# A change to a kernel

A Trainium2 kernel in raw Bass for eight cores. Each change is traced through the code before it is run; then its result is given, and at the end why.

## The inputs

From the reference program:

~~~python
kernel_name = 'mk_decoder_preln_d1_seqx_r4_006ba0'
~~~

The reference program's inputs, by name, type and shape, before any split over the cores:

~~~text
x: float32 [32, 128, 512]
ctx_512: float32 [32, 128, 128]
L0_attn_W_in: float32 [512, 1536]
L0_attn_b_in: float32 [1536]
L0_attn_W_out: float32 [512, 512]
L0_attn_b_out: float32 [512]
L0_attn_gamma: float32 [512]
L0_attn_beta: float32 [512]
L0_ffn_W_r: float32 [8, 512]
L0_ffn_b_r: float32 [8]
L0_ffn_W1: float32 [2048, 512]
L0_ffn_b1: float32 [2048]
L0_ffn_W2: float32 [512, 2048]
L0_ffn_b2: float32 [512]
L0_ffn_A1: float32 [8, 8, 512]
L0_ffn_B1: float32 [8, 2048, 8]
L0_ffn_A2: float32 [8, 8, 2048]
L0_ffn_B2: float32 [8, 512, 8]
~~~

## The kernel

This version passes the check below. Parts that the changes do not touch are left out, as marked.

~~~python
from contextlib import ExitStack
import numpy as np
import concourse.bass as bass
from concourse import mybir
F32 = mybir.dt.float32
F16 = mybir.dt.float16
ALU = mybir.AluOpType
ACT = mybir.ActivationFunctionType
AX = mybir.AxisListType
NCORES = 8
P = 128
BATCH, S, D = 32, 128, 512
ROWS = BATCH // NCORES
GB = 2
NG = ROWS // GB
T = GB * S
KC = D // P
F = 2048
FC = F // P
NH, KVH, DH = 32, 8, 16
HPG = NH // KVH
PAIRS = NH // 2
SLOT = 64
NE, R = 8, 8
ER = NE * R
# ... lines 26 to 33 left out
SW = 2.0 ** 10
# ... lines 35 to 38 left out
RING = 8
# ... lines 40 to 42 left out
    def __init__(self, sem, per_group, by=1):
        self.sem, self.per_group, self.by = sem, per_group, by
    def count(self, g, k=None):
        k = self.per_group if k is None else k
        return g * (self.per_group * self.by) + k * self.by
class Chain:
    def __init__(self, eng, sig):
        self.eng, self.sig, self.g, self.n = eng, sig, 0, 0
# ... lines 51 to 55 left out
    def link(self, instruction):
        self.step(instruction)
        self.eng.wait_ge(self.sig.sem, self.sig.count(self.g, self.n))
    def end(self):
        assert self.n == self.sig.per_group, (self.sig.sem, self.n)
def build(nc, x_d, keys_d, ctx_d, kconst_d, w_in_d, cols_d, b_kv_d, w_out_d, b_out_d,
          a1r_d, b_r_d, w1t_d, w2t_d, b2_d, b1t_d, a2t_d, b2t_d, rope_d, kd_d, out_d):
    ctx = ExitStack()
    with ctx:
        def sb(name, shape, dt=F32):
            return ctx.enter_context(nc.sbuf_tensor(name, shape, dt))
        def sem(name):
            return ctx.enter_context(nc.semaphore(name))
        def sig(name, per_group, by=1):
            return Signal(sem(name), per_group, by)
# ... lines 71 to 77 left out
        a2 = sb("a2", [P, FC, 2, ER], F16)
        lb1h = sb("lb1h", [P, F], F16)
        lb1l = sb("lb1l", [P, F], F16)
        lb2h = sb("lb2h", [P, D], F16)
        lb2l = sb("lb2l", [P, D], F16)
# ... lines 83 to 90 left out
        cos, sin = rope[:, 0, :], rope[:, 1, :]
        idf = sb("idf", [P, P])
        idb = sb("idb", [P, P], F16)
# ... lines 94 to 99 left out
        def part_b(i, n=1):
            return region_b[:, i:i + n, :].rearrange("p a n -> p (a n)")
        X = sb("X", [P, NG, GB, D])
# ... lines 103 to 117 left out
        ffn_scratch = sb("ffn_scratch", [P, 1536])
        rot = [[t.rearrange("p (i h n) -> p i h n", i=2, h=2) for t in (part_b(7), r1)] for r1 in (ffn_scratch[:, 0:1024], part_b(4))]
        EX = sb("EX", [P, 2, HPG * P])
        prs = [t.bitcast(F16).rearrange("p (b h n) -> p b h n", b=GB, h=2)
               for t in (EX[:, :, :].rearrange("p b n -> p (b n)"), part_b(5))]
# ... lines 123 to 127 left out
        QA0 = sb("QA0", [P, GB, KC, S])
        QA = [QA0, part_b(6).rearrange("p (b k t) -> p b k t", b=GB, k=KC)]
        qas0 = sb("qas0", [P, 2, KC, T], F16)
        qas = [qas0, halves(part_b(1))]
# ... lines 132 to 138 stand in the diff
        QxT = [[pairs(KV0[:, 0, :, :].rearrange("p h n -> p (h n)")), pairs(t)]
               for t in (ffn_scratch[:, 0:1024], part_b(6))]
        ex = [EX[:, 0, :], EX[:, 1, :], *(Q2[:, i, :] for i in range(2)),
              KV0[:, 1, 0, :], ffn_scratch[:, 1024:1536], *(part_b(4)[:, i * D:(i + 1) * D] for i in range(2))]
        OT = [qas0[:, i].rearrange("p k t -> p (k t)").bitcast(F32) for i in range(2)]
        keys = part_b(6)[:, 0:ROWS * S].rearrange("p (r t) -> p r t", r=ROWS)
        khl = part_b(6)[:, ROWS * S:].bitcast(F16).rearrange("p (a r t) -> p a r t", a=2, r=ROWS)
        kx = sb("kx", [P, GB, KVH, 2, P], F16)
        vst = KV0[:, 1, 0, 0:GB * P].rearrange("p (b n) -> p b n", b=GB)
        vf = sb("vf", [P, GB, KVH, 2 * DH])
        Qx0 = sb("Qx0", [P, NH, SLOT], F16)
        Qx = [Qx0[:, :, :], XN[:, :, :].rearrange("p b n -> p (b n)").bitcast(F16).rearrange("p (h e) -> p h e", h=NH)]
# ... lines 151 to 156 left out
        lg = sb("lg", [P, GB, NE])
        top = sb("top", [P, 5, GB])
        sel = sb("sel", [P, 8, GB, NE])
# ... lines 160 to 163 left out
        both = sb("both", [P, GB])
        routing = sb("routing", [P, 6 * GB * P // 2])
        zf = routing[:, 0:2 * GB * ER].rearrange("p (b k e) -> p b k e", b=GB, k=2)
        zz = routing[:, 2 * GB * ER:4 * GB * ER].bitcast(F16).rearrange("p (b k h e) -> p b k h e", b=GB, k=2, h=2)
        drho = routing[:, 4 * GB * ER:4 * GB * ER + GB * P].rearrange("p (b n) -> p b n", b=GB)
# ... lines 169 to 179 stand in the diff
        stages += [(i, 2 * D, D) for i in range(KC)]
        stages += [(0, 0, KC * U1W), (0, KC * U1W, D), (0, KC * U1W + D, FC * ER)]
        stages += [(i, 0, 2048) for i in range(KC)]
        banks = [ctx.enter_context(nc.psum_tensor(f"bank{i}", [P, 512], F32)) for i in range(8)]
# ... lines 184 to 190 stand in the diff
        A_B = [AB[3], UB]
        O_B = [AB[0], UB]
        Y_B = [[AB[4], AB[3]], [FB[0], FB[1]]]
# ... lines 194 to 225 left out
        rot_done = [sig(f"kv_of_row{b}_rotated", 1) for b in range(GB)]
# ... lines 227 to 283 left out
        pool_x = sig("pool_step_x", 2 * GB)
        f1_ps = sig("hidden1_in_psum", FC)
        h1_rdy = sig("hidden1_ready", FC)
# ... lines 287 to 307 stand in the diff
        pieces = []
        for k in range(KC):
            pieces.append(([((0, P), w_in_v[:, k, D:])], (2 * D,), w_in[:, 0, k, D:], w_in[:, 1, k, D:], SW))
        for k in range(KC):
            pieces.append(([((0, P), w_in_v[:, k, 0:D])], (D,), w_in[:, 0, k, 0:D], w_in[:, 1, k, 0:D], SW))
        pieces.append(([((0, P), w_out_d.rearrange("(k p) n -> p k n", p=P))], (KC, D), w_out[:, 0], w_out[:, 1], SW))
        pieces.append(([((0, P), a1r_d.rearrange("(k p) n -> p k n", p=P))], (KC, U1W), a1r[:, :, 0, :], a1r[:, :, 1, :], SW))
        pieces.append(([((0, ER), b2t_d), ((ER, P), b2t_d)], (D,), lb2h[:, :], lb2l[:, :], LORA_SCALE * SW))
        pieces.append(([((0, P), a2t_d.rearrange("(c p) n -> p c n", p=P))], (FC, ER), a2[:, :, 0, :], a2[:, :, 1, :], SW))
        pieces.append(([((0, ER), b1t_d), ((ER, P), b1t_d)], (F,), lb1h[:, :], lb1l[:, :], LORA_SCALE * SW))
        for k in range(KC):
            pieces.append(([((0, P), w1_v[:, k, :])], (F,), w1[:, 0, k, :], w1[:, 1, k, :], SW))
# ... lines 320 to 326 left out
        def staged(i, rows=P):
            shape = pieces[i][1]
            place, first, _ = stages[slot_of[i]]
# ... lines 330 to 333 left out
        def split_before(i):
            place, first, n = stages[slot_of[i]]
# ... lines 336 to 345 left out
        def _(sp):
            def load_piece(i):
                if i >= BEFORE_W2:
                    sp.wait_ge(x1_rdy.sem, x1_rdy.count(NG - 1))
                if split_before(i):
                    wait_split(sp, split_before(i))
                for (r0, r1), src in pieces[i][0]:
                    sp.dma_start(staged(i)[r0:r1], src).then_inc(s_stage[slot_of[i]], 16)
            def spread_keys(g):
                for a in range(2):
                    for i, part in enumerate((0, 0, 1)):
                        at = a * SLOT + i * DH
                        sp.dma_start(kx[at:at + DH, :, :, a, :],
                                     kd_d[part, g * GB:(g + 1) * GB].rearrange("b (g d) t -> d b g t", d=DH)).then_inc(kx_in.sem, 16)
            def store_max(g, b):
                sp.wait_ge(mT_rdy.sem, mT_rdy.count(g, b + 1))
                for a in range(2):
                    for i in range(2):
                        at = a * SLOT + 3 * DH + i
                        sp.dma_start(QxT[g][b][at:at + 1, :, :], mT[a * PAIRS:(a + 1) * PAIRS, b, i, :]).then_inc(mT_in[b].sem, 16)
            sp.dma_start(cols[:, :], cols_d).then_inc(s_cols, 16)
            sp.dma_start(X[:, 0, :, :], x_d[0:GB].rearrange("b s d -> s b d")).then_inc(x_in[0], 16)
            for i in range(KC):
                load_piece(i)
            sp.dma_start(X[:, 1, :, :], x_d[GB:2 * GB].rearrange("b s d -> s b d")).then_inc(x_in[1], 16)
            sp.dma_start(bkv[:, :], b_kv_d.partition_broadcast(P)).then_inc(s_bkv, 16)
            for i in range(KC, W_OUT):
                load_piece(i)
            sp.dma_start(rope[:, :, :], rope_d).then_inc(s_rope, 16)
            load_piece(W_OUT)
            sp.dma_start(keys[:, :, :], keys_d.rearrange("b n t -> n b t")).then_inc(s_kc, 16)
            sp.dma_start(bout[:, :], b_out_d.partition_broadcast(P)).then_inc(s_rows, 16)
            sp.dma_start(b2b[:, :], b2_d.partition_broadcast(P)).then_inc(s_rows, 16)
            sp.dma_start(brb[:, :], b_r_d.partition_broadcast(P)).then_inc(s_rows, 16)
            for i in range(W_OUT + 1, W_OUT + 6):
                load_piece(i)
            sp.wait_ge(s_khi, 1)
            sp.wait_ge(s_klo, 1)
            sp.dma_start(kd_d.rearrange("a b n t -> n a b t"), khl[:, :, :, :]).then_inc(s_kd, 16)
            sp.wait_ge(s_const, N_CONST)
            for a in range(2):
                at = a * SLOT + 3 * DH
                sp.dma_start(kx[at:at + DH, :, :, a, :], kconst_d).then_inc(s_kconst, 16)
            sp.wait_ge(s_kd, 16)
            spread_keys(0)
            sp.wait_ge(pr_hi.sem, pr_hi.count(0))
            sp.wait_ge(pr_lo.sem, pr_lo.count(0))
            sp.dma_start(vst, ctx_d[0:GB].rearrange("b t n -> t b n")).then_inc(v_in.sem, 16)
            load_piece(W_OUT + 6)
            store_max(0, 0)
# ... lines 396 to 401 stand in the diff
            sp.dma_start(vst, ctx_d[GB:2 * GB].rearrange("b t n -> t b n")).then_inc(v_in.sem, 16)
            for i in range(BEFORE_W2, n_pieces):
                load_piece(i)
            for b in range(GB):
                store_max(1, b)
            for g in range(NG):
                for b in range(GB):
                    sp.wait_ge(out_rdy.sem, out_rdy.count(g, b + 1))
                    sp.dma_start(out_d[g * GB + b], OUT[:, b, :]).then_inc(out_st.sem, 16)
            sp.wait_ge(out_st.sem, out_st.count(NG - 1))
        @block.gpsimd
        def _(pool):
            for i, v in enumerate((EPS, -0.5, -1.0, SA)):
                pool.memset(small[:, i, :], v).then_inc(s_pconst, 1)
            pool.memset(idf[:, :], 0.0).then_inc(s_pconst, 1)
            pool.memset(idb[:, :], 0.0).then_inc(s_pconst, 1)
# ... lines 418 to 435 left out
            def norm_scales(g):
# ... lines 437 to 447 left out
                pool.tensor_tensor(n[:, 6, :], n[:, 0, :], ones[:, 0:GB], ALU.add).then_inc(base1.sem, 1)
                n1.end()
            def add_bout(g, b):
                pool.wait_ge(base_rdy.sem, base_rdy.count(g, b + 1))
                pool.tensor_tensor(X[:, g, b, :], X[:, g, b, :], bout[:, :], ALU.add).then_inc(bo_added.sem, 1)
# ... lines 453 to 462 left out
            def rotate_sum(g, b):
# ... lines 464 to 466 left out
                pool.tensor_tensor(kv, by_cos, by_sin, ALU.add).then_inc(rot_done[b].sem, 1)
                pool.wait_ge(rot_done[b].sem, rot_done[b].count(g))
                pool.tensor_tensor(KV[g][:, b, 0, :], KV[g][:, b, 0, :], KV[g][:, b, 1, :], ALU.mult).then_inc(pr_rdy[b].sem, 1)
            def token_weights(g, b):
                w = wn[:, g, b:b + 1]
                pool.wait_ge(norms.sem, norms.count(g, 2 * (b + 1)))
                l1.link(pool.tensor_tensor(w, ss[:, g, b, 0:1], ss[:, g, b, 1:2], ALU.mult))
                l1.link(pool.tensor_tensor(w, w, small[:, 1, 0:1], ALU.pow))
                pool.tensor_tensor(w, w, small[:, 3, 0:1], ALU.mult).then_inc(wn_rdy.sem, 1)
            def query_norm(g, b):
                pool.wait_ge(stats2.sem, stats2.count(g, b + 1))
                rsqrt(xc, nrm[:, g, 8, b:b + 1], mv[:, g, 1, b, 1:2], nrm[:, g, 7, b:b + 1]).then_inc(norm2.sem, 1)
# ... lines 479 to 490 stand in the diff
            pool.wait_ge(s_rope, 16)
            l1.begin(0)
# ... lines 493 to 519 left out
            ffn_norm(0, 0)
            ffn_norm(0, 1)
            xc.end()
# ... lines 523 to 535 stand in the diff
            act.activation(ones16[:, :], ones[:, 0:1], ACT.Copy).then_inc(s_ones16, 1)
            def scale_weights(i):
                act.wait_ge(s_stage[slot_of[i]], stage_count(i))
                act.activation(staged(i), staged(i), ACT.Copy, scale=pieces[i][4]).then_inc(s_scaled, 1)
            def high_weights(i):
# ... lines 541 to 544 left out
                act.activation(pieces[i][2], staged(i), ACT.Copy, scale=1.0 if i in POOL_PIECES else pieces[i][4]).then_inc(s_hi, 1)
            def scale_xn(g, b):
                act.wait_ge(xnT_ps.sem, xnT_ps.count(g, b + 1))
                for k in range(KC):
                    cs = slice(k * P, (k + 1) * P)
                    last = act.activation(xn1[g][:, b, cs], TURN_B[g][b][:, cs], ACT.Identity, scale=gamma[:, k:k + 1], bias=beta[:, k:k + 1])
                last.then_inc(xg_rdy.sem, 1)
            def make_base(g):
                act.wait_ge(base1.sem, base1.count(g))
                act.wait_ge(pool_n1.sem, pool_n1.count(g))
                for b in range(GB):
                    act.wait_ge(xn_rdy.sem, xn_rdy.count(g, b + 1))
                    act.activation(X[:, g, b, :], X[:, g, b, :], ACT.Identity, scale=nrm[:, g, 6, b:b + 1], bias=nrm[:, g, 5, b:b + 1]).then_inc(base_rdy.sem, 1)
            def high_xn(g, b):
                act.wait_ge(xg_rdy.sem, xg_rdy.count(g, b + 1))
                act.activation(xnT[g][:, 0, :, b * S:(b + 1) * S], xn1[g][:, b, :].rearrange("p (k t) -> p k t", k=KC), ACT.Copy, scale=SX).then_inc(xn_hi.sem, 1)
# ... lines 561 to 565 left out
            def high_product(g, b):
                act.wait_ge(pr_rdy[b].sem, pr_rdy[b].count(g))
                act.wait_ge(wn_rdy.sem, wn_rdy.count(g, b + 1))
                act.activation(prs[g][:, b, 0, :], KV[g][:, b, 0, :], ACT.Copy, scale=wn[:, g, b:b + 1]).then_inc(pr_hi.sem, 1)
            def scale_q(g, b):
                act.wait_ge(a_rdy.sem, a_rdy.count(g, b + 1))
                act.wait_ge(q_ps.sem, q_ps.count(g))
                for c in range(KC):
                    src = Q_B[g][c // 2][:, (c % 2) * T + b * S:(c % 2) * T + (b + 1) * S]
                    act.activation(QA[g][:, b, c, :], src, ACT.Identity,
                                   scale=acol[:, g, b, c:c + 1], bias=bqa[:, g, b, c:c + 1]).then_inc(qa_rdy.sem, 1)
            def high_keys():
                act.wait_ge(s_kc, 16)
                act.activation(khl[:, 0], keys[:, :, :], ACT.Copy, scale=SQ).then_inc(s_khi, 1)
            def high_values(g, b):
# ... lines 581 to 583 left out
                act.activation(vf[:, b, :, 0:DH], vst[:, b, :].rearrange("p (g e) -> p g e", g=KVH), ACT.Copy).then_inc(v_rdy.sem, 1)
            def high_query(g, b):
# ... lines 586 to 589 left out
                act.activation(Qx[b].rearrange("p h (s e) -> p h s e", e=DH)[:, :, 0:3:2, :],
                               Q2[:, b, :].rearrange("p (h e) -> p h e", h=NH).unsqueeze(2).to_broadcast([P, NH, 2, DH]), ACT.Copy, scale=SQ).then_inc(qx_hi.sem, 1)
            def second_queries(g, b):
                act.wait_ge(qxT_ps.sem, qxT_ps.count(g, 2 * b + 2))
                src = AB[2][:, :].bitcast(F16).rearrange("p (q t) -> p q t", t=P)
                act.activation(QxT[g][b][:, PAIRS // 2:, :], src, ACT.Copy).then_inc(qxT_b.sem, 1)
            def exps(g, b, u):
# ... lines 597 to 604 left out
                act.activation(ex[n % RING], AB[1 + u % 2][:, :], ACT.Exp, scale=SCORE_SCALE / (SQ * SQ), bias=lnsa[:, :]).then_inc(ex_rdy.sem, 1)
            def copy_values(g, b, h):
# ... lines 607 to 609 left out
                act.activation(OT[h], AB[3 + h][:, :], ACT.Copy).then_inc(ot_rdy.sem, 1)
            def high_h3(g, b):
                act.wait_ge(h3T_ps.sem, h3T_ps.count(g, b + 1))
                act.activation(h3T[:, 0, :, b * S:(b + 1) * S], AB[b][:, :].rearrange("p (k t) -> p k t", k=KC), ACT.Copy, scale=SX).then_inc(h3_hi.sem, 1)
            def router_exps(g):
                act.wait_ge(top_rdy.sem, top_rdy.count(g))
                for b in range(GB):
                    act.activation(sel[:, 7, b, :], lg[:, b, :], ACT.Exp, bias=top[:, 1, b:b + 1], accum_out=sume[:, b:b + 1]).then_inc(rho_rdy.sem, 1)
                    act.activation(rho[:, b:b + 1], top[:, 2, b:b + 1], ACT.Exp, bias=top[:, 1, b:b + 1]).then_inc(rho_rdy.sem, 1)
            def gelu(g, c, out, product, done, read):
                act.wait_ge(product.sem, product.count(g, c + 1))
                if c >= 2:
# ... lines 622 to 631 stand in the diff
            high_weights(1)
            act.wait_ge(s_cols, 16)
            scale_xn(0, 0)
# ... lines 635 to 725 left out
        def _(dve):
# ... lines 727 to 732 left out
            for e in range(NE):
                dve.memset(descend[:, e:e + 1], float(NE - e)).then_inc(s_const, 1)
            dve.wait_ge(s_cols, 16)
            dve.wait_ge(s_const, N_CONST)
            l1, xc, ff, turned = Chain(dve, dve_l1), Chain(dve, dve_x), Chain(dve, dve_ff), Chain(dve, dve_rot)
            def low_weights(i, part=0, parts=1):
                loads, shape, hi, lo, scale = pieces[i]
# ... lines 740 to 745 left out
            def low_keys():
                dve.wait_ge(s_khi, 1)
                dve.scalar_tensor_tensor(khl[:, 1], keys[:, :, :], SQ, khl[:, 0], ALU.mult, ALU.subtract).then_inc(s_klo, 1)
# ... lines 749 to 756 left out
            def norm_x(g):
                dve.wait_ge(norm1.sem, norm1.count(g))
                for b in range(GB):
                    dve.tensor_scalar(xn1[g][:, b, :], X[:, g, b, :], mv[:, g, 0, b, 0:1], nrm[:, g, 4, b:b + 1], ALU.subtract, ALU.mult).then_inc(xn_rdy.sem, 1)
            def low_xn(g, b):
                dve.wait_ge(xn_hi.sem, xn_hi.count(g, b + 1))
                bs = slice(b * S, (b + 1) * S)
                dve.scalar_tensor_tensor(xnT[g][:, 1, :, bs], xn1[g][:, b, :].rearrange("p (k t) -> p k t", k=KC), SX, xnT[g][:, 0, :, bs], ALU.mult, ALU.subtract).then_inc(xn_lo.sem, 1)
            def bias_kv(g, b):
                dve.wait_ge(s_bkv, 16)
                dve.wait_ge(kv_ps.sem, kv_ps.count(g, b + 1))
                for h in range(2):
                    dve.scalar_tensor_tensor(KV[g][:, b, h, :], KV_B[g][b][h][:, :], 1.0 / (SX * SW), bkv[:, h * D:(h + 1) * D], ALU.mult, ALU.add).then_inc(kv_rdy.sem, 1)
            def rotate(g, b):
# ... lines 771 to 781 left out
                dve.tensor_tensor(kv, by_cos, by_sin, ALU.add).then_inc(rot_done[b].sem, 1)
                dve.wait_ge(rot_done[b].sem, rot_done[b].count(g))
                dve.tensor_tensor(KV[g][:, b, 0, :], KV[g][:, b, 0, :], KV[g][:, b, 1, :], ALU.mult).then_inc(pr_rdy[b].sem, 1)
            def low_product(g, b):
                dve.wait_ge(pr_hi.sem, pr_hi.count(g, b + 1))
                dve.scalar_tensor_tensor(prs[g][:, b, 1, :], KV[g][:, b, 0, :], wn[:, g, b:b + 1], prs[g][:, b, 0, :], ALU.mult, ALU.subtract).then_inc(pr_lo.sem, 1)
# ... lines 788 to 793 left out
            def split_qa(g, b):
                bs = slice(b * S, (b + 1) * S)
                dve.wait_ge(qa_rdy.sem, qa_rdy.count(g, KC * (b + 1)))
                dve.tensor_copy(qas[g][:, 0, :, bs], QA[g][:, b]).then_inc(qa_hi.sem, 1)
                dve.wait_ge(qa_hi.sem, qa_hi.count(g, b + 1))
                dve.tensor_tensor(qas[g][:, 1, :, bs], QA[g][:, b], qas[g][:, 0, :, bs], ALU.subtract).then_inc(qa_lo.sem, 1)
            def make_x1(g, b):
                dve.wait_ge(y_ps.sem, y_ps.count(g, b + 1))
                dve.wait_ge(bo_added.sem, bo_added.count(g, b + 1))
                dve.scalar_tensor_tensor(X[:, g, b, :], Y_B[g][b][:, :], 1.0 / (SQ * SW), X[:, g, b, :], ALU.mult, ALU.add).then_inc(x1_rdy.sem, 1)
# ... lines 804 to 806 left out
            def make_query(g, b):
                dve.wait_ge(norm2.sem, norm2.count(g, b + 1))
                dve.tensor_scalar(Q2[:, b, :], X[:, g, b, :], mv[:, g, 1, b, 0:1], nrm[:, g, 8, b:b + 1], ALU.subtract, ALU.mult).then_inc(q2_rdy.sem, 1)
            def low_query(g, b):
# ... lines 811 to 816 left out
                dve.scalar_tensor_tensor(Qx[b][:, :, DH:2 * DH], Q2[:, b, :].rearrange("p (h e) -> p h e", h=NH), SQ, Qx[b][:, :, 0:DH], ALU.mult, ALU.subtract).then_inc(qx_lo.sem, 1)
            def first_queries(g, b):
                dve.wait_ge(qxT_ps.sem, qxT_ps.count(g, 2 * b + 1))
                src = AB[1][:, :].bitcast(F16).rearrange("p (q t) -> p q t", t=P)
                dve.tensor_copy(QxT[g][b][:, 0:PAIRS // 2, :], src).then_inc(qxT_a.sem, 1)
            def take_max(g, b, u):
                dve.wait_ge(sc_ps.sem, sc_ps.count(g, KVH * b + u + 1))
                dve.tensor_reduce(negm[:, b, :, 2 * u:2 * u + 2].rearrange("p a q -> p q a"), AB[3 + u % 2][:, :].rearrange("p (q a t) -> p q a t", q=2, a=2),
                                  AX.X, ALU.max, negate=True).then_inc(max_done.sem, 1)
            def split_max(g, b):
# ... lines 827 to 829 left out
                dve.scalar_tensor_tensor(mT[:, b, 1, :], rows, 1.0 / SM, mT[:, b, 0, :], ALU.mult, ALU.subtract).then_inc(mT_rdy.sem, 1)
            def divide_values(g, b, h):
# ... lines 832 to 835 left out
                dve.tensor_tensor(ON[:, h, :].rearrange("t (p g e) -> t p g e", p=HPG, g=HPG), acc[:, :, :, 0:DH],
                                  sums.to_broadcast([P, HPG, HPG, DH]), ALU.mult).then_inc(on_rdy.sem, 1)
            def add_attention(g, b, h):
                dve.wait_ge(on_rdy.sem, on_rdy.count(g, 2 * b + h + 1))
                half = slice(h * D // 2, (h + 1) * D // 2)
                dve.tensor_tensor(X[:, g, b, half], X[:, g, b, half], ON[:, h, :], ALU.add).then_inc(x2_rdy.sem, 1)
# ... lines 842 to 844 left out
            def make_h3(g, b):
                dve.wait_ge(norm3.sem, norm3.count(g, b + 1))
                dve.tensor_scalar(XN[:, b, :], X[:, g, b, :], mv[:, g, 2, b, 0:1], nrm[:, g, 9, b:b + 1], ALU.subtract, ALU.mult).then_inc(h3_rdy.sem, 1)
            def low_h3(g, b):
                dve.wait_ge(h3_hi.sem, h3_hi.count(g, b + 1))
                bs = slice(b * S, (b + 1) * S)
                dve.scalar_tensor_tensor(h3T[:, 1, :, bs], AB[b][:, :].rearrange("p (k t) -> p k t", k=KC), SX, h3T[:, 0, :, bs], ALU.mult, ALU.subtract).then_inc(h3_lo.sem, 1)
# ... lines 852 to 861 left out
            def rank(g):
# ... lines 863 to 865 left out
                first_of(lg[:, :, :], top[:, 0, :], sel[:, 2])
                xc.link(dve.scalar_tensor_tensor(sel[:, 3], sel[:, 2], -HUGE, lg[:, :, :], ALU.mult, ALU.add))
                dve.tensor_reduce(top[:, 2, :].unsqueeze(2), sel[:, 3], AX.X, ALU.max).then_inc(top_rdy.sem, 1)
            def route(g):
                dve.wait_ge(top_rdy.sem, top_rdy.count(g))
                first_of(sel[:, 3], top[:, 2, :], sel[:, 4])
                u1 = rt[:, :, 0:ER].rearrange("p b (e r) -> p b e r", r=R)
                def masked(k, m):
                    return dve.tensor_tensor(zf[:, :, k, :].rearrange("p b (e r) -> p b e r", r=R), u1,
                                             sel[:, m].unsqueeze(3).to_broadcast([P, GB, NE, R]), ALU.mult)
                xc.step(masked(0, 2))
                xc.link(dve.tensor_tensor(sel[:, 5], sel[:, 4], sel[:, 2], ALU.subtract))
                xc.link(masked(1, 5))
# ... lines 879 to 884 stand in the diff
            def finish_routing(g):
                dve.wait_ge(zT_ps.sem, zT_ps.count(g))
                dve.tensor_copy(zT[:, :, :], AB[0][:, 0:T].bitcast(F16).rearrange("p (k t) -> p k t", k=2)).then_inc(zT_rdy.sem, 1)
# ... lines 888 to 893 stand in the diff
                ff.link(dve.reciprocal(w1st[:, :], sume[:, :]))
                ff.link(dve.tensor_tensor(both[:, :], rho1[:, :], w1st[:, :], ALU.mult))
                ff.link(dve.tensor_scalar(w1st[:, :], w1st[:, :], 1.0 / (SH * SW), None, ALU.mult))
            def weigh_hidden(g, c):
# ... lines 898 to 905 stand in the diff
                if c >= 2:
                    dve.wait_ge(hs_lo.sem, hs_lo.count(g, c - 1))
                dve.scalar_tensor_tensor(HS[:, s, :], H1[:, s, :], SH, T2[:, s, :], ALU.mult, ALU.add).then_inc(hs_rdy.sem, 1)
            def low_sum(g, c):
                dve.wait_ge(hs_hi.sem, hs_hi.count(g, c + 1))
# ... lines 911 to 931 stand in the diff
                dve.wait_ge(yf_ps.sem, yf_ps.count(g, b + 1))
                dve.wait_ge(b2_added.sem, b2_added.count(g, b + 1))
                dve.scalar_tensor_tensor(OUT[:, b, :], bank[:, :], w1st[:, b:b + 1], X[:, g, b, :], ALU.mult, ALU.add).then_inc(out_rdy.sem, 1)
# ... lines 935 to 1048 left out
            for c in range(FC + 2):
# ... lines 1050 to 1052 left out
                    first_queries(1, c // 2 - 1)
                if c in (10, 14):
                    split_max(1, c // 4 - 2)
# ... lines 1056 to 1061 stand in the diff
                    weigh_hidden(0, c - 1)
                if c in W2_LOW:
                    i, half = divmod(W2_LOW.index(c), 2)
                    low_weights(BEFORE_W2 + i, half, 2)
                if c == FC + 1:
                    for b in range(GB):
                        add_b2(0, b)
# ... lines 1069 to 1076 stand in the diff
                    end_row(1, 0, 1)
                    stats_x2(1, 0)
                if n == 13:
# ... lines 1080 to 1093 left out
            xc.end()
            ff.end()
            finish_routing(1)
# ... lines 1097 to 1102 stand in the diff
                    weigh_hidden(1, c - 1)
# ... lines 1104 to 1110 stand in the diff
        @block.tensor
        def _(pe):
            AHEAD = 3
            LAG = 4
            PASSES = ((0, 0), (0, 1), (1, 0))
            mm = pe.matmul
            def keep_warm(bank, count):
                for _ in range(count):
                    mm(bank[:, 0:P], idb[:, :], idb[:, :], start=True, stop=True)
            def turn(src, b, bank, src_count, done):
                pe.wait_ge(*src_count)
                for k in range(KC):
                    last = pe.transpose(bank[:, k * P:(k + 1) * P], src[:, b, k * P:(k + 1) * P], idf[:, :])
                last.then_inc(done.sem, 1)
# ... lines 1125 to 1134 left out
            def project_kv(g, b, half):
# ... lines 1136 to 1142 left out
                bs = slice(b * S, (b + 1) * S)
                for k in range(2 * half, 2 * half + 2):
                    if g == 0:
                        wait_split(pe, k + 1)
                    for xp in range(2):
                        for h in range(2):
                            for wp in range(2 - xp):
                                last = mm(out[h][:, :], xnT[g][:, xp, k, bs], w_in[:, wp, k, (1 + h) * D:(2 + h) * D],
                                          start=(k == 0 and xp == 0 and wp == 0), stop=(k == KC - 1 and xp == 1),
                                          skip_group_check=True)
                if half == 1:
                    last.then_inc(kv_ps.sem, 1)
            def project_q(g, c):
# ... lines 1156 to 1160 left out
                for k in range(KC):
                    for xp, wp in PASSES:
                        last = mm(Q_B[g][c // 2][:, (c % 2) * T:(c % 2 + 1) * T], w_in[:, wp, k, c * P:(c + 1) * P], xnT[g][:, xp, k, :],
                                  start=(k == 0 and (xp, wp) == PASSES[0]), stop=(k == KC - 1 and (xp, wp) == PASSES[-1]))
                if c % 2 == 1:
                    last.then_inc(q_ps.sem, 1)
            def sum_tokens(g, b):
# ... lines 1168 to 1173 left out
                for c in range(KC):
                    col = b * KC + c
                    for part in range(2):
                        last = mm(A_B[g][:, col:col + 1], prs[g][:, b, part, c * P:(c + 1) * P], ones16[:, :], start=(part == 0), stop=(part == 1))
                last.then_inc(a_ps.sem, 1)
            def project_y(g, b, chunks):
# ... lines 1180 to 1188 left out
                for c in chunks:
                    for xp, wp in PASSES:
                        last = mm(Y_B[g][b][:, :], qas[g][:, xp, c, b * S:(b + 1) * S], w_out[:, wp, c, :],
                                  start=(c == 0 and (xp, wp) == PASSES[0]), stop=(c == KC - 1 and (xp, wp) == PASSES[-1]))
                if chunks[-1] == KC - 1:
                    last.then_inc(y_ps.sem, 1)
            def turn_queries(g, b):
# ... lines 1196 to 1204 left out
                for q in range(PAIRS):
                    dst = AB[1 + q // 8][:, :].bitcast(F16)[:, (q % 8) * P:(q % 8 + 1) * P]
                    last = pe.transpose(dst, Qx[b][:, 2 * q:2 * q + 2, :].rearrange("p h e -> p (h e)"), idb[:, :])
                    if q % 8 == 7:
                        last.then_inc(qxT_ps.sem, 1)
# ... lines 1210 to 1214 left out
            def scores_for_max(g, b, u):
                n = KVH * b + u
                bank = AB[3 + u % 2]
# ... lines 1218 to 1229 left out
                for q in range(2):
                    last = mm(bank[:, q * 2 * P:(q + 1) * 2 * P], QxT[g][b][:, 2 * u + q, :],
                              kx[:, b, u, :, :].rearrange("p h t -> p (h t)"), start=True, stop=True)
                last.then_inc(sc_ps.sem, 1)
            def shifted_scores(g, b, u):
# ... lines 1235 to 1241 left out
                for a in range(2):
                    last = mm(AB[1 + u % 2][:, a * 2 * P:(a + 1) * 2 * P], kx[:, b, u, a, :],
                              QxT[g][b][:, 2 * u:2 * u + 2, :].rearrange("p q t -> p (q t)"), start=True, stop=True)
                last.then_inc(st_ps.sem, 1)
            def weigh_values(g, b, h):
# ... lines 1247 to 1253 left out
                for i in range(HPG):
                    last = mm(AB[3 + h][i * 2 * DH:(i + 1) * 2 * DH, :], vf[:, b, HPG * h + i, :], ex[(n + i) % RING], start=True, stop=True, skip_group_check=True)
                last.then_inc(pv_done.sem, 1)
            def turn_values(g, b, h):
# ... lines 1258 to 1260 left out
                elif g == 0:
                    if b:
                        pe.wait_ge(a_rdy.sem, a_rdy.count(1))
# ... lines 1264 to 1270 stand in the diff
                    for q in range(2):
                        at, src = (2 * q + a) * P, (2 * a + q) * P
                        last = pe.transpose(O_B[b][:, at:at + P], OT[h][:, src:src + P], idf[:, :])
                last.then_inc(o_ps.sem, 1)
            def adapter_and_router(g, b):
                pe.wait_ge(h3_lo.sem, h3_lo.count(g, b + 1))
                at = b * 2 * U1W
                bs = slice(b * S, (b + 1) * S)
                for k in range(KC):
                    mm(AB[0][:, at:at + 2 * U1W], h3T[:, 0, k, bs], a1r[:, k, :, :].rearrange("p h w -> p (h w)"),
                       start=(k == 0), stop=False, skip_group_check=True)
                    last = mm(AB[0][:, at:at + U1W], h3T[:, 1, k, bs], a1r[:, k, 0, :], start=False, stop=(k == KC - 1), skip_group_check=True)
                last.then_inc(u1_ps.sem, 1)
            def turn_routing(g):
                pe.wait_ge(zz_rdy.sem, zz_rdy.count(g))
                for k in range(2):
                    for b in range(GB):
                        dst = AB[0][:, 0:T].bitcast(F16)[:, (k * GB + b) * S:(k * GB + b + 1) * S]
                        last = pe.transpose(dst, zz[:, b, k].rearrange("p h e -> p (h e)"), idb[:, :])
                last.then_inc(zT_ps.sem, 1)
                pe.wait_ge(drho_rdy.sem, drho_rdy.count(g))
# ... lines 1292 to 1297 stand in the diff
                    if g == 0:
                        wait_split(pe, BEFORE_W2)
                        pe.wait_ge(x1_rdy.sem, x1_rdy.count(1))
# ... lines 1301 to 1304 left out
                cs = slice(c * P, (c + 1) * P)
                for k in range(KC):
                    for xp, wp in PASSES:
                        mm(HB[g][c][:, 0:T], w1[:, wp, k, cs], h3T[:, xp, k, :], start=(k == 0 and (xp, wp) == PASSES[0]), stop=False,
                           skip_group_check=True)
            def adapter_in(g, c, k):
                cs = slice(c * P, (c + 1) * P)
                mm(HB[g][c][:, 0:T], lb1h[:, cs], zT[:, k, :], start=False, stop=False, skip_group_check=True)
                return mm(HB[g][c][:, 0:T], lb1l[:, cs], zT[:, k, :], start=False, stop=True, skip_group_check=True)
# ... lines 1314 to 1316 left out
                    pe.wait_ge(rhoB_rdy.sem, rhoB_rdy.count(g))
                adapter_in(g, c, 0).then_inc(f1_ps.sem, 1)
# ... lines 1319 to 1340 stand in the diff
                for xp, wp in PASSES:
                    mm(bank[:, :], hs[:, xp, c, b * S:(b + 1) * S], w2[:, wp, c, :], start=(c == 0 and (xp, wp) == PASSES[0]), stop=False,
                       skip_group_check=True)
# ... lines 1344 to 1351 left out
                width_chunk(b, FB[b], c)
            def width_out_last(g, c):
                pe.wait_ge(hs_hi.sem, hs_hi.count(g, c + 1))
# ... lines 1355 to 1370 stand in the diff
            turn_xn(0, 0)
            turn_xn(0, 1)
            keep_warm(AB[0], WARM_UP[1])
# ... lines 1374 to 1424 left out
            turn_h3(0, 1)
            adapter_and_router(0, 1)
            for c in range(AHEAD):
# ... lines 1428 to 1433 stand in the diff
                for _ in range(count):
                    b, c = w2_steps.pop(0)
                    width_out(0, b, c)
                    if c == FC - 1:
                        adapter_up(0, b, FB[b])
            for c in range(FC + 2):
                at = divmod(2 * (c - 4), KVH)
                if AHEAD + 3 <= c < FC:
                    hidden(0, c)
                if 4 <= c < 12:
                    scores_for_max(1, *at)
# ... lines 1445 to 1458 left out
                if 4 <= c < 12:
                    scores_for_max(1, at[0], at[1] + 1)
                if c in (2, 4):
                    turn_queries(1, c // 2 - 1)
                if c in (9, 13):
                    turn_max(1, c // 4 - 2)
                if c == 2:
                    keep_warm(UB, WARM_UP[3])
                if c == 3:
                    hidden(0, AHEAD + 2)
            second_down(0, FC - 1)
            w2_next(W2_BESIDE[0])
            for n in range(GB * KVH + LAG):
# ... lines 1472 to 1475 left out
                if n in TURN_AT:
                    turn_values(1, *divmod(TURN_AT.index(n), 2))
# ... lines 1478 to 1485 stand in the diff
            adapter_and_router(1, 0)
            w2_next(W2_BESIDE[2])
            turn_h3(1, 1)
            w2_next(W2_BESIDE[3])
            adapter_and_router(1, 1)
            w2_next(len(w2_steps))
# ... lines 1492 to 1497 stand in the diff
                if c == 0:
                    first_hidden(1, 0)
# ... lines 1500 to 1513 left out
            second_down(1, FC - 1)
            for c in range(FC - 2, FC):
# ... lines 1516 to 1522 stand in the diff
WARM_UP = (90, 36, 16, 24)
N_PCONST = 8
N_CONST = 6 + NE
N_ROWS = 3
WEIGH_AT = (5, 9, 13, 16)
EVAC_AT = (6, 10, 14)
# ... lines 1529 to 1575 left out
~~~

## The check

Each version is built for the chip and then run in the instruction-level simulator with its race detector on. The run must end, and the outputs must be finite and agree with the reference within bounds. A version can fail by a data race, a semaphore race, a deadlock, NaN or inf, wrong values, a read of memory that it has not written, or a refusal by the build. The simulator fills memory that was never written with NaN and refuses most reads of bytes that still belong to an earlier tile.

## Change 1, to the kernel above

~~~diff
--- before.py
+++ after.py
@@ -132,7 +132,6 @@
         Q2 = QA0[:, :, :, :].rearrange("p b k t -> p b (k t)")
         ON = KV0[:, 1, 1, :].rearrange("p (h n) -> p h n", h=2)
         T2 = ffn_scratch[:, 0:512].rearrange("p (s t) -> p s t", s=2)
-        t2s = ffn_scratch[:, 512:1024].bitcast(F16).rearrange("p (s a t) -> p s a t", s=2, a=2)
         HS = ffn_scratch[:, 1024:1536].rearrange("p (s t) -> p s t", s=2)
         def pairs(flat):
             return flat.bitcast(F16).rearrange("p (q t) -> p q t", t=P)
@@ -169,11 +168,12 @@
         zT = sb("zT", [P, 2, T], F16)
         rhoB = sb("rhoB", [P, T])
         hs = sb("hs", [P, 2, FC, T], F16)
-        u2, us, z2f, z2g = (T2[:, i // 2, (i % 2) * GB * ER:(i % 2 + 1) * GB * ER].rearrange("p (b e) -> p b e", b=GB)
-                            for i in range(4))
-        z2s = sin[:, 0:GB * ER].bitcast(F16).rearrange("p (b h e) -> p b h e", b=GB, h=2)
-        z2T = cos[:, 0:GB * P // 2].bitcast(F16).rearrange("p (b t) -> p b t", b=GB)
+        z2f = T2[:, 0, :]
+        z2T = cos.bitcast(F16).rearrange("p (a t) -> p a t", a=2)
+        maskT = sin[:, 0:T // 2].bitcast(F16)
+        masks = sin[:, T // 2:].bitcast(F16).rearrange("p (b k e) -> p b k e", b=GB, k=2)
         hs_flat = hs[:, :, :, :].rearrange("p a c t -> p (a c t)").bitcast(F32)
+        a2f = part_b(7).rearrange("p (c e) -> p c e", c=FC)
         places = [hs_flat[:, 0:2048], hs_flat[:, 2048:4096], part_b(0, 2), part_b(2, 2), part_b(4, 2)]
         stages = [(i, 0, 2048) for i in range(5)]
         stages[:KC] = [(i, 0, 2 * D) for i in range(KC)]
@@ -184,7 +184,7 @@
         FB, UB, AB = banks[0:2], banks[2], banks[3:8]
         YL = AB[0:2]
         HB = [[FB[0], AB[3], AB[4], FB[1]] + [(third, FB[0], FB[1])[(c - 4) % 3] for c in range(4, FC)] for third in (AB[0], AB[2])]
-        UBv = UB[:, :].rearrange("p (b h e) -> p b h e", b=4, h=2)
+        MASK_B = UB[:, T:].bitcast(F16)[:, 0:T]
         TURN_B = [[FB[0], FB[1]], [FB[0], FB[1]]]
         KV_B = [[[AB[3], AB[4]], [UB, AB[0]]], [[FB[0], FB[1]], [UB, AB[0]]]]
         Q_B = [[AB[1], AB[2]], [FB[0], FB[1]]]
@@ -287,21 +287,21 @@
         f2_ps = sig("hidden2_in_psum", FC)
         h2_rdy = sig("hidden2_ready", FC)
         t2_rdy = sig("weighted2_ready", FC)
-        t2_hi = sig("weighted2_high", FC)
-        t2_lo = sig("weighted2_low", FC)
         hs_rdy = sig("hidden_sum_ready", FC)
         hs_hi = sig("hidden_sum_high", FC)
         hs_lo = sig("hidden_sum_low", FC)
+        s_a2f = sem("adapter_down_in_fp32_loaded")
         u2_used = sig("u2_product_done", FC)
         us_ps = sig("u2_and_us_in_psum", 1)
         z2_rdy = sig("z2_parts_ready", 1)
-        z2T_ps = sig("z2T_in_psum", 1)
-        z2T_rdy = sig("z2T_ready", 1)
+        mk_rdy = sig("expert_masks_ready", 2)
+        mk_ps = sig("expert_masks_in_psum", 1)
+        mkT_rdy = sig("expert_masks_turned", 1)
         yf_ps = sig("ffn_out_in_psum", GB)
         b2_added = sig("b2_added", GB)
         out_rdy = sig("out_ready", GB)
         out_st = sig("out_stored", GB, 16)
-        dve_ff = sig("vector_step_ffn", 9)
+        dve_ff = sig("vector_step_ffn", 6)
         w_in_v = w_in_d.rearrange("(k p) n -> p k n", p=P)
         w1_v = w1t_d.rearrange("(k p) n -> p k n", p=P)
         w2_v = w2t_d.rearrange("(c p) n -> p c n", p=P)
@@ -396,6 +396,8 @@
             load_piece(W_OUT + 7)
             store_max(0, 1)
             load_piece(W_OUT + 8)
+            sp.wait_ge(rot_done[0].sem, rot_done[0].count(1))
+            sp.dma_start(a2f, a2t_d.rearrange("(c p) n -> p c n", p=P)).then_inc(s_a2f, 16)
             sp.wait_ge(st_ps.sem, st_ps.count(0))
             spread_keys(1)
             sp.wait_ge(pv_done.sem, pv_done.count(0))
@@ -479,12 +481,6 @@
             def ffn_norm(g, b):
                 pool.wait_ge(stats3.sem, stats3.count(g, b + 1))
                 rsqrt(xc, nrm[:, g, 9, b:b + 1], mv[:, g, 2, b, 1:2], nrm[:, g, 10, b:b + 1]).then_inc(norm3.sem, 1)
-            def low_weighted(g, c):
-                pool.wait_ge(t2_hi.sem, t2_hi.count(g, c + 1))
-                if c >= 2:
-                    pool.wait_ge(u2_used.sem, u2_used.count(g, c - 1))
-                s = c % 2
-                pool.tensor_tensor(t2s[:, s, 1, :], T2[:, s, :], t2s[:, s, 0, :], ALU.subtract).then_inc(t2_lo.sem, 1)
             pool.wait_ge(s_const, N_CONST)
             norm_scales(0)
             norm_scales(1)
@@ -523,13 +519,9 @@
             xc.begin(1)
             for b in range(GB):
                 query_norm(1, b)
-            for c in range(FC):
-                low_weighted(0, c)
             ffn_norm(1, 0)
             ffn_norm(1, 1)
             xc.end()
-            for c in range(FC):
-                low_weighted(1, c)
         @block.scalar
         def _(act):
             act.wait_ge(s_const, 1)
@@ -622,10 +614,6 @@
                     act.wait_ge(read.sem, read.count(g, c - 1))
                 act.activation(out[:, c % 2, :], HB[g][c][:, 0:T], ACT.Gelu_apprx_tanh, bias=b1c[:, c:c + 1], scale=1.0 / (SX * SW)).then_inc(done.sem, 1)
             def high_hidden(g, c):
-                act.wait_ge(t2_rdy.sem, t2_rdy.count(g, c + 1))
-                if c >= 2:
-                    act.wait_ge(u2_used.sem, u2_used.count(g, c - 1))
-                act.activation(t2s[:, c % 2, 0, :], T2[:, c % 2, :], ACT.Copy).then_inc(t2_hi.sem, 1)
                 act.wait_ge(hs_rdy.sem, hs_rdy.count(g, c + 1))
                 act.activation(hs[:, 0, c, :], HS[:, c % 2, :], ACT.Copy).then_inc(hs_hi.sem, 1)
             high_weights(0)
@@ -879,6 +867,9 @@
                 xc.link(dve.tensor_scalar(zz[:, :, :, 0, :], zf[:, :, :, :], 1.0 / SW, None, ALU.mult))
                 dve.scalar_tensor_tensor(zz[:, :, :, 1, :].rearrange("p b k e -> p (b k) e"), zf[:, :, :, :].rearrange("p b k e -> p (b k) e"), 1.0 / SW,
                                          zz[:, :, :, 0, :].rearrange("p b k e -> p (b k) e"), ALU.mult, ALU.subtract).then_inc(zz_rdy.sem, 1)
+                for k, (m, scale) in enumerate(((5, 1.0), (2, 1.0 / SW))):
+                    dve.tensor_scalar(masks[:, :, k, :].rearrange("p b (e r) -> p b e r", r=R), sel[:, m].unsqueeze(3).to_broadcast([P, GB, NE, R]),
+                                      scale, None, ALU.mult).then_inc(mk_rdy.sem, 1)
                 dve.wait_ge(rho_rdy.sem, rho_rdy.count(g))
                 for b in range(GB):
                     dve.tensor_scalar(drho[:, b, :], idf[:, :], rho[:, b:b + 1], None, ALU.mult).then_inc(drho_rdy.sem, 1)
@@ -888,6 +879,9 @@
                 dve.wait_ge(rho_ps.sem, rho_ps.count(g))
                 dve.tensor_scalar(rhoB[:, :], AB[1][:, 0:T], SH, None, ALU.mult).then_inc(rhoB_rdy.sem, 1)
                 dve.wait_ge(rhoB_rdy.sem, rhoB_rdy.count(g))
+            def keep_masks(g):
+                dve.wait_ge(mk_ps.sem, mk_ps.count(g))
+                dve.tensor_copy(maskT, MASK_B).then_inc(mkT_rdy.sem, 1)
             def expert_weights(g):
                 ff.begin(g)
                 ff.step(dve.tensor_scalar(rho1[:, :], rho[:, :], 1.0, None, ALU.add))
@@ -898,8 +892,7 @@
                 s = c % 2
                 dve.wait_ge(h2_rdy.sem, h2_rdy.count(g, c + 1))
                 if c >= 2:
-                    dve.wait_ge(t2_hi.sem, t2_hi.count(g, c - 1))
-                    dve.wait_ge(t2_lo.sem, t2_lo.count(g, c - 1))
+                    dve.wait_ge(u2_used.sem, u2_used.count(g, c - 1))
                 dve.tensor_tensor(T2[:, s, :], H2[:, s, :], rhoB[:, :], ALU.mult).then_inc(t2_rdy.sem, 1)
                 dve.wait_ge(t2_rdy.sem, t2_rdy.count(g, c + 1))
                 dve.wait_ge(h1_rdy.sem, h1_rdy.count(g, c + 1))
@@ -911,21 +904,11 @@
                 dve.tensor_tensor(hs[:, 1, c, :], HS[:, c % 2, :], hs[:, 0, c, :], ALU.subtract).then_inc(hs_lo.sem, 1)
             def adapter_out(g):
                 dve.wait_ge(us_ps.sem, us_ps.count(g))
-                dve.wait_ge(t2_lo.sem, t2_lo.count(g))
-                dve.wait_ge(hs_rdy.sem, hs_rdy.count(g))
-                ff.link(dve.tensor_reduce(T2[:, 0, :].rearrange("p (b e) -> p b e", e=ER).unsqueeze(3),
-                                          UBv.rearrange("p b h e -> p b e h"), AX.X, ALU.add))
-                def masked(dst, src, m):
-                    return dve.tensor_tensor(dst.rearrange("p b (e r) -> p b e r", r=R), src.rearrange("p b (e r) -> p b e r", r=R),
-                                             sel[:, m].unsqueeze(3).to_broadcast([P, GB, NE, R]), ALU.mult)
-                ff.link(masked(z2f[:, :, :], us[:, :, :], 2))
-                ff.link(masked(z2g[:, :, :], u2[:, :, :], 5))
-                ff.link(dve.tensor_tensor(z2f[:, :, :], z2f[:, :, :], z2g[:, :, :], ALU.add))
-                ff.link(dve.tensor_scalar(z2s[:, :, 0, :], z2f[:, :, :], 1.0 / SW, None, ALU.mult))
-                dve.scalar_tensor_tensor(z2s[:, :, 1, :], z2f[:, :, :], 1.0 / SW, z2s[:, :, 0, :], ALU.mult, ALU.subtract).then_inc(z2_rdy.sem, 1)
-            def keep_z2(g):
-                dve.wait_ge(z2T_ps.sem, z2T_ps.count(g))
-                dve.tensor_copy(z2T[:, :, :], UB[:, 0:GB * S // 2].bitcast(F16).rearrange("p (b t) -> p b t", b=GB)).then_inc(z2T_rdy.sem, 1)
+                dve.wait_ge(u2_used.sem, u2_used.count(g))
+                dve.wait_ge(mkT_rdy.sem, mkT_rdy.count(g))
+                ff.link(dve.tensor_tensor(z2f, UB[:, 0:T], maskT, ALU.mult))
+                ff.link(dve.tensor_copy(z2T[:, 0, :], z2f))
+                dve.tensor_tensor(z2T[:, 1, :], z2f, z2T[:, 0, :], ALU.subtract).then_inc(z2_rdy.sem, 1)
             def add_b2(g, b):
                 dve.scalar_tensor_tensor(X[:, g, b, :], b2b[:, :], both[:, b:b + 1], X[:, g, b, :], ALU.mult, ALU.add).then_inc(b2_added.sem, 1)
             def output(g, b, bank):
@@ -1056,6 +1039,8 @@
                 if 4 <= c < 12:
                     for u in (2 * (c % 4), 2 * (c % 4) + 1):
                         take_max(1, c // 4 - 1, u)
+                if c == 2:
+                    keep_masks(0)
                 if c >= 2:
                     low_sum(0, c - 2)
                 if 1 <= c <= FC:
@@ -1069,8 +1054,6 @@
             for n in range(GB * KVH):
                 if n == 4:
                     adapter_out(0)
-                if n == 8:
-                    keep_z2(0)
                 if n == 7:
                     end_row(1, 0, 0)
                 if n == 11:
@@ -1097,6 +1080,8 @@
             dve.wait_ge(out_st.sem, out_st.count(0))
             expert_weights(1)
             for c in range(FC + 2):
+                if c == 2:
+                    keep_masks(1)
                 if c >= 2:
                     low_sum(1, c - 2)
                 if 1 <= c <= FC:
@@ -1104,7 +1089,6 @@
                 if c in (4, 6):
                     add_b2(1, (c - 4) // 2)
             adapter_out(1)
-            keep_z2(1)
             for b in range(GB):
                 output(1, b, YL[b])
             ff.end()
@@ -1264,7 +1248,7 @@
                     else:
                         pe.wait_ge(kv_rdy.sem, kv_rdy.count(1))
                 elif b:
-                    pe.wait_ge(z2T_rdy.sem, z2T_rdy.count(0))
+                    pe.wait_ge(z2_rdy.sem, z2_rdy.count(0))
                 else:
                     pe.wait_ge(h2_rdy.sem, h2_rdy.count(0))
                 for a in range(2):
@@ -1292,6 +1276,11 @@
                 for b in range(GB):
                     last = mm(AB[1][:, b * S:(b + 1) * S], ones[:, :], drho[:, b, :], start=True, stop=True)
                 last.then_inc(rho_ps.sem, 1)
+            def turn_masks(g):
+                pe.wait_ge(mk_rdy.sem, mk_rdy.count(g))
+                for b in range(GB):
+                    last = pe.transpose(MASK_B[:, b * S:(b + 1) * S], masks[:, b].rearrange("p k e -> p (k e)"), idb[:, :])
+                last.then_inc(mk_ps.sem, 1)
             def hidden(g, c):
                 if c == 0:
                     pe.wait_ge(h3_lo.sem, h3_lo.count(g))
@@ -1319,22 +1308,18 @@
             def second_hidden(g, c):
                 pe.wait_ge(h1_rdy.sem, h1_rdy.count(g, c + 1))
                 adapter_in(g, c, 1).then_inc(f2_ps.sem, 1)
-            def down(c, at, hi, lo, first):
-                mm(UB[:, at:at + 2 * ER], hi, a2[:, c, :, :].rearrange("p h e -> p (h e)"), start=first, stop=False, skip_group_check=True)
-                return mm(UB[:, at:at + ER], lo, a2[:, c, 0, :], start=False, stop=(c == FC - 1), skip_group_check=True)
             def second_down(g, c):
-                pe.wait_ge(t2_lo.sem, t2_lo.count(g, c + 1))
-                pe.wait_ge(t2_hi.sem, t2_hi.count(g, c + 1))
-                for b in range(GB):
-                    bs = slice(b * S, (b + 1) * S)
-                    last = down(c, b * 2 * ER, t2s[:, c % 2, 0, bs], t2s[:, c % 2, 1, bs], c == 0 and b == 0)
-                last.then_inc(u2_used.sem, 1)
+                pe.wait_ge(t2_rdy.sem, t2_rdy.count(g, c + 1))
+                if c == 0:
+                    pe.wait_ge(s_a2f, 16)
+                    pe.wait_ge(mkT_rdy.sem, mkT_rdy.count(g))
+                mm(UB[0:ER, 0:T], a2f[:, c, :], T2[:, c % 2, :], start=(c == 0), stop=(c == FC - 1), skip_group_check=True).then_inc(u2_used.sem, 1)
             def sum_down(g, c):
                 pe.wait_ge(hs_lo.sem, hs_lo.count(g, c + 1))
                 pe.wait_ge(hs_hi.sem, hs_hi.count(g, c + 1))
-                for b in range(GB):
-                    bs = slice(b * S, (b + 1) * S)
-                    last = down(c, (2 + b) * 2 * ER, hs[:, 0, c, bs], hs[:, 1, c, bs], False)
+                for xp, wp in PASSES:
+                    last = mm(UB[ER:P, 0:T], a2[:, c, wp, :], hs[:, xp, c, :], start=(c == 0 and (xp, wp) == PASSES[0]),
+                              stop=(c == FC - 1 and (xp, wp) == PASSES[-1]), skip_group_check=True)
                 if c == FC - 1:
                     last.then_inc(us_ps.sem, 1)
             def width_chunk(b, bank, c):
@@ -1355,16 +1340,12 @@
                 pe.wait_ge(hs_lo.sem, hs_lo.count(g, c + 1))
                 for b in range(GB):
                     width_chunk(b, YL[b], c)
-            def turn_z2(g):
+            def adapter_up(g, b, bank):
                 pe.wait_ge(z2_rdy.sem, z2_rdy.count(g))
-                for b in range(GB):
-                    dst = UB[:, 0:GB * S // 2].bitcast(F16)[:, b * S:(b + 1) * S]
-                    last = pe.transpose(dst, z2s[:, b].rearrange("p h e -> p (h e)"), idb[:, :])
-                last.then_inc(z2T_ps.sem, 1)
-            def adapter_up(g, b, bank):
-                pe.wait_ge(z2T_rdy.sem, z2T_rdy.count(g))
-                mm(bank[:, :], z2T[:, b, :], lb2h[:, :], start=False, stop=False, skip_group_check=True)
-                mm(bank[:, :], z2T[:, b, :], lb2l[:, :], start=False, stop=True, skip_group_check=True).then_inc(yf_ps.sem, 1)
+                bs = slice(b * S, (b + 1) * S)
+                for xp, wp in PASSES:
+                    last = mm(bank[:, :], z2T[:, xp, bs], (lb2h, lb2l)[wp][:, :], start=False, stop=((xp, wp) == PASSES[-1]), skip_group_check=True)
+                last.then_inc(yf_ps.sem, 1)
             pe.wait_ge(s_pconst, N_PCONST)
             pe.wait_ge(s_const, N_CONST)
             keep_warm(AB[0], WARM_UP[0])
@@ -1428,6 +1409,7 @@
                 hidden(0, c)
             keep_warm(AB[1], WARM_UP[2])
             turn_routing(0)
+            turn_masks(0)
             hidden(0, AHEAD)
             w2_steps = [(b, c) for b in range(GB) for c in range(FC)]
             def w2_next(count):
@@ -1478,8 +1460,6 @@
                 if n == 1:
                     for c in range(FC - 2, FC):
                         sum_down(0, c)
-                if n == 6:
-                    turn_z2(0)
                 if n == 17:
                     turn_h3(1, 0)
                 w2_next(W2_BESIDE[1][n])
@@ -1492,6 +1472,7 @@
             for c in range(AHEAD):
                 hidden(1, c)
             turn_routing(1)
+            turn_masks(1)
             for c in range(FC + 2):
                 if AHEAD + 3 <= c < FC:
                     hidden(1, c)
@@ -1516,7 +1497,6 @@
                 sum_down(1, c)
             for c in range(FC - 2, FC):
                 width_out_last(1, c)
-            turn_z2(1)
             for b in range(GB):
                 adapter_up(1, b, YL[b])
 NORM_STEPS = 6
~~~

### Trace

1. Hunks in order.
 - t2s is removed. z2f is now T2[:,0,:], z2T takes all of `cos`, maskT takes `sin[:, 0:128]`, masks take `sin[:, 128:]`, and a2f is part_b(7).
 - UBv gives way to MASK_B, the fp16 columns of UB from fp32 column 256 on.
 - Semaphores: t2_hi, t2_lo and z2T_* go; s_a2f, mk_rdy (2), mk_ps and mkT_rdy arrive; dve_ff goes from 9 to 6.
 - SP gains a wait on rot_done[0] and the a2f load.
 - Pool loses low_weighted, and ACT loses the t2s copy.
 - DVE: route writes masks; keep_masks is new; weigh_hidden waits u2_used; adapter_out is rewritten; keep_z2 goes; keep_masks is called at c == 2.
 - PE: turn_masks is new; second_down is one fp32 matmul into UB[0:64]; sum_down writes UB[64:128]; turn_z2 goes; adapter_up makes three passes; turn_values(1,1) waits z2_rdy.

2. Shapes. `rot` splits 1024 words as i=2, h=2, n=256, which fits a cos row of 256 words; the rope allocation itself is left out. z2T is then 512 fp16 = 2×256. maskT is 128 words = 256 fp16. masks is 128 words = 2·2·64 fp16. a2f is 16·64 = 1024 words, one part. MASK_B is 256 fp16 in 128 words, UB columns 256 to 383. All fit.

3. Values. T2 carries SH and a2f is unscaled, so UB[0:64] carries SH. hs carries SH and a2 carries SW, so UB[64:128] carries SH·SW. Mask half k=0 is sel[5]·1.0 and half k=1 is sel[2]/SW; transposed, they land on partitions 0..63 and 64..127. Both halves of z2f carry SH. The old code added the two masked products; now lb2h and lb2l, whose rows are b2t twice, do that sum by contraction. Passes (0,0), (0,1), (1,0) are the usual split. The values agree.

4. Accumulation. second_down(c=0) has start on quadrants 0 and 1, and sum_down(c=0) has start on quadrants 2 and 3. The Trainium skill's PSUM page makes the cleared region one bank times the written quadrants, so neither clears the other's bits. M=64 at partition 64 is a legal column tile. Both operands of the first are fp32, as in `mm(AB[1]..., ones, drho)`.

5. Counts. expert_weights makes 1 step and 3 links, and adapter_out makes 2 links: 6, matching dve_ff. mk_rdy gets 2 per group from the two tensor_scalars. s_a2f gets one increment of 16, and the wait is for 16.

6. Does masks in `sin` overwrite the rotation table of group 1? `pe.wait_ge(a_rdy.sem, a_rdy.count(1))` stands before turn_values(0,1). That count needs the group 1 products, hence both rotations. The router of row 1, and so route(0), follows from those turned values. The chain orders the write.

7. a2f in part_b(7): `sp.wait_ge(rot_done[0].sem, rot_done[0].count(1))` waits for 2, which the second rotation of row 0 gives after reading its products. `places` reaches parts 0 to 5 only. Some allocations (h3T, xnT) are left out, so no other user of part 7 can be named. Could SP block for ever? Rotation of group 1 needs no later SP load: spread_keys(1), the second vst and w2 all serve later work. Group 0 has its max rows and values issued already.

8. T2 reuse. weigh_hidden(g,c) for c=2 waits u2_used.count(g,1), the increment of second_down(0), which read slot 0. For c=15 it waits for count 14, meaning c=13 is done. adapter_out waits for all 16 before z2f overwrites slot 0. second_down's t2_rdy wait covers its operand. This holds.

9. adapter_out reads UB[:,0:256] (PSUM) with maskT (SBUF): one PSUM operand, legal. It waits us_ps, u2_used and mkT_rdy. turn_values(1,1) writes UB only after z2_rdy, whose increment follows the UB read through two links. adapter_up(0) reads z2T before PE reaches us_ps(1), so the group 1 overwrite is ordered.

10. UB between turn_masks(0) and keep_masks(0). PE issues turn_masks(0) before its loop. DVE reads UB in `dve.tensor_copy(maskT, MASK_B)` at its c == 2, after mk_ps. Who else writes UB meanwhile? At PE c == 2 comes `keep_warm(UB, WARM_UP[3])`: 24 matmuls into UB[:,0:128]. keep_warm has no wait in its body.

11. Does the mkT_rdy wait in second_down(0,0) stand before keep_warm? Lines 1445 to 1458 are left out. However, keep_warm's start=True writes into UB[:,0:128] would destroy a u2 partial sum begun earlier, in the passing kernel as well. Also, second_down(0, FC-1) sits after a loop whose last c is 17, so the loop's form is second_down(0, c-3), first at c = 3. The mkT_rdy wait is therefore later than keep_warm.

12. Is there another order? In PE's c == 2, `turn_queries(1, 0)` comes just before keep_warm. In the DVE loop the line of first_queries(1, c // 2 - 1), which for row 0 waits `qxT_ps.count(1, 1)`, is printed ahead of keep_masks(0); its exact guard is left out, and its index gives row 0 at c = 2 and at c = 3. That wait is met half-way through turn_queries(1,0). If that copy is at c = 2, PE then has eight transposes left and goes into the 24 warm-up matmuls, while DVE does one PSUM copy and then reads UB. None of this puts the mask read before keep_warm. weigh_hidden(0,1), whose product PE could wait on, comes after keep_masks on DVE, and PE at c = 2 has no printed need of it.

13. Does it matter that the bytes differ (columns 0..127 against 256..383)? The PSUM page says a TensorE write and a VectorE read of one bank and quadrant collide whatever the address. All four quadrants are shared here. By the rough lengths above, the read may fall inside the warm-up burst.

14. Group 1: no keep_warm on UB is printed there. second_down(1,0) waits mkT_rdy(1), and sum_down lags behind it, so its mask read is guarded. turn_masks(1) follows the DVE reads of O_B[1] through mk_rdy(1).

15. Weighing. Arithmetic, counts, waits of removed blocks and the table reuse close, apart from the unseen users of part 7. One place stays open: keep_warm(UB) on PE against keep_masks(0) on DVE, the same bank, with nothing ordering them and likely overlap. The forecast is a PSUM bank conflict reported as a data race, with some doubt left by the unprinted loop lines.

Verdict before the run: it fails with a data race (chance of passing: 22 in 100).

### Result

The version failed with a data race.

~~~text
PsumBankConflict: PSUM bank conflict (core 0): DVE READ(bank2) and the earlier PE WRITE(bank2) both use PSUM bank 2, partitions 0-31, and nothing orders them: the earlier instruction is PE instruction #702 and engine DVE is only synchronized with PE instructions through #646.
Prior Instruction I-2543 :  PE Matmult out=[dt.float32@bank2_set:[[512, 128], [1, 128]]] in=[dt.float16@idb_set:[[128, 128], [1, 128]], dt.float16@idb_set:[[128, 128], [1, 128]]] start_tensor_calc=True stop_tensor_calc=True tile_size=(128, 128) tile_position=(0, 0) 
Current Instruction I-1233 : DVE TensorCopy wait:S[expert_masks_in_psum]>=1 out=[dt.float16@rope_set+512:[[1024, 128], [1, 256]]] in=[dt.float16@bank2_set+512:[[1024, 128], [1, 256]]]  update:S[expert_masks_turned]++1
~~~

## Trying a fix

Steps 10 to 13 found it: PE #702 is a `keep_warm(UB, WARM_UP[3])` matmul, and `keep_masks(0)` is the DVE read of bank2, ordered only behind PE #646. The warm-up must wait for `mkT_rdy`; no other printed UB write precedes that wait.

~~~diff
--- before.py
+++ after.py
@@ -1446,4 +1446,5 @@
                     turn_max(1, c // 4 - 2)
                 if c == 2:
+                    pe.wait_ge(mkT_rdy.sem, mkT_rdy.count(0))
                     keep_warm(UB, WARM_UP[3])
                 if c == 3:
~~~

The warm-up now starts after the DVE copy has read UB, so the pair is ordered. Ahead of that copy DVE needs the first hidden chunk and, if `first_queries(1, 0)` stands before it, the first half of `turn_queries(1, 0)`, both likely issued by PE before this wait, so no cycle is expected. No count or space changes. The remaining risk is a later fault the stop hid: the quadrant-wise accumulation in UB, a user of part 7, or the numerical bounds. Chance of passing: 80 in 100.

The patched version passed the check.

The run confirms that ordering the warm-up behind `mkT_rdy` clears the report and closes no cycle; the patched version was not run on a chip. It cures the fault and keeps the whole change, giving up the overlap of the warm-up with the mask copy. "No other printed UB write precedes that wait" is false: `turn_masks(0)` does, ordered by `mk_ps`. The forecast's "both likely issued" guessed at left-out loop lines only for the first hidden chunk: the call `turn_queries(1, c // 2 - 1)` is printed ahead of the wait at `c == 2`.

## Why change 1 failed

The rule that decides is the bank rule of the printed message and of the PSUM page of the Trainium skill: two engines in one bank and quadrant conflict, whatever the address, when nothing orders them. In the earlier kernel no vector access of UB is printed at this point; its adapter read came after the products, behind `us_ps`. On a chip an overlap would raise PSUM_COLLISION and can return wrong mask data. Whether the two overlap in time there is not run.

The trace in hindsight. Step 10 found the pair and step 13 applied the bank rule. The result settles step 11's conclusion that the `mkT_rdy` wait does not precede the warm-up, and step 12's that no other edge orders them. Steps 11 and 12 leaned on left-out lines: the loop form of `second_down` and the guard of `first_queries` were inferred. Step 7's unseen users of part 7 are settled for the checker by the patched version, which keeps a2f there. Step 13's overlap in time is a rough estimate that the message neither needs nor confirms.

To carry over. When a change makes another engine read a PSUM bank at a new time, list every TensorE write around it to that bank in a quadrant that the access touches, dummy warm-up matmuls in other columns included, and find the wait that keeps each apart from the read.
